# A change to a kernel

A Trainium2 kernel in raw Bass. Each change is traced through the code before it is run; then its result is given, and at the end why.

## The inputs

From the reference program:

~~~python
kernel_name = 'mk_gnn_ffn_d2_gnn_r8_1ed52c'
~~~

The reference program's inputs, by name, type and shape:

~~~text
x: float32 [6250, 256]
src: int32 [106250]
dst: int32 [106250]
edge_weight: float32 [106250]
L0_gnn_W6: float32 [256, 256]
L0_gnn_b6: float32 [256]
L0_gnn_W7: float32 [256, 256]
L0_gnn_b7: float32 [256]
L0_gnn_Wp: float32 [256, 256]
L0_gnn_bp: float32 [256]
L0_ffn_Wr: float32 [256, 8]
L0_ffn_br: float32 [8]
L0_ffn_W1: float32 [8, 256, 512]
L0_ffn_b1: float32 [8, 512]
L0_ffn_W2: float32 [8, 512, 256]
L0_ffn_b2: float32 [8, 256]
L0_ffn_gamma: float32 [256]
L0_ffn_beta: float32 [256]
L1_gnn_W1: float32 [256, 256]
L1_gnn_b1: float32 [256]
L1_gnn_W2: float32 [256, 256]
L1_gnn_b2: float32 [256]
L1_ffn_gate_w: float32 [256, 8]
L1_ffn_gate_b: float32 [8]
L1_ffn_w1: float32 [8, 256, 1024]
L1_ffn_b1: float32 [8, 1024]
L1_ffn_w2: float32 [8, 1024, 256]
L1_ffn_b2: float32 [8, 256]
~~~

## The kernel

This version passes the check below. Parts that the changes do not touch are left out, as marked.

~~~python
import concourse.bass as bass
from concourse import mybir
from contextlib import ExitStack
N = 6250
D = 256
NE = 106250
P = 128
NT = -(-N // P)
NP = NT * P
LAST = N - (NT - 1) * P
U = 7
VR = 4
RL = 4 * U
GROUPS = ((0, 2), (2, 4), (4, 5), (5, 6), (6, 7))
NI = NT // U
KC = D // P
ROW1 = D + 4
Q = 4
RS_ = 8
PX = (NT - 1) * D // (Q * ROW1)
ROUND = RS_ + PX
PXT = -(-PX * Q * ROW1 // D)
NB = -(-NE // (P * P))
NC = -(-(-(-NE // P)) // 16) * 16
NGR = NC // Q
AHEAD = 4
BEHIND = 5
W = 64
LOW = 64
HIGH = NP // LOW
NPW = NP + W
# ... lines 32 to 36 left out
NG = -(-NE // (P * P)) * P // Q
BK = 4
# ... lines 39 to 45 left out
HALF = (CAP + 1) // 2
DUMP = E1 * CAP
CLEAR = -(-DUMP // (16 * P))
# ... lines 49 to 54 stand in the diff
    def __init__(self, sem, base=0):
        self.sem, self.base, self.k, self.i, self.per = sem, base, 0, None, 0
    def tell(self, ins, n=1):
# ... lines 58 to 60 left out
    def now(self, back=0):
        v = self.base + self.k - back
# ... lines 63 to 71 left out
def gnn_ffn(nc, x, src, dst, edge_weight, W6, b6, W7, b7, Wp, bp, Wr, br, W1a, b1a, W2a, b2a, gamma, beta,
            G1, g1, G2, g2, gate_w, gate_b, w1, b1, w2, b2, out):
    f32, i32, u32, i16, bf16 = (mybir.dt.float32, mybir.dt.int32, mybir.dt.uint32, mybir.dt.int16, mybir.dt.bfloat16)
    ALU, ACT, AX, ENG = mybir.AluOpType, mybir.ActivationFunctionType, mybir.AxisListType, mybir.EngineType
    def ts(t, w):
        return bass.ds(t * w, w)
# ... lines 78 to 80 left out
    tab2 = nc.dram_tensor("tab2", [NP, D], f32).ap()
# ... lines 82 to 89 left out
    with ctx:
        def sb(name, shape, dt=f32):
            return ctx.enter_context(nc.sbuf_tensor(name, shape, dt))
        def sem(name):
            return ctx.enter_context(nc.semaphore(name))
        X = sb("X", [P, NT * D])
        ACC = sb("ACC", [P, (NT + 1) * D])
        WORK = sb("WORK", [P, 14912])
# ... lines 98 to 101 left out
        XIN = sb("XIN", [P, U * D])
        XT = sb("XT", [P, U * D])
        WA = sb("WA", [P, KC * D])
        WBC = sb("WBC", [P, 2 * KC * D])
        BA = sb("BA", [P, D])
        BB = sb("BB", [P, D])
        BC = sb("BC", [P, D])
        GAM = sb("GAM", [P, D])
        BET = sb("BET", [P, D])
        IDN = sb("IDN", [P, P])
# ... lines 112 to 118 stand in the diff
        IOTA = sb("IOTA", [P, P], i16)
        VALID = sb("VALID", [P, NT])
        MV = sb("MV", [P, NT * 2])
        RS = sb("RS", [P, NT])
        SD = sb("SD", [P, NT])
        DINV = sb("DINV", [P, NT])
# ... lines 125 to 144 left out
        ZERO = sb("ZERO", [P, 1])
# ... lines 146 to 157 left out
        PSA = ctx.enter_context(nc.psum_tensor("PSA", [P, 8 * 512], f32))
        PS = [PSA[:, b * 512:(b + 1) * 512] for b in range(8)]
# ... lines 160 to 188 left out
        SEL = [v[:, k * Q * P:(k + 1) * Q * P] for v, n in ((XIN, 3), (XT, 2)) for k in range(n)]
# ... lines 190 to 197 left out
        EXF = XIN[0:1, 2 * NG:3 * NG + 1]
        SPT = XIN[0:1, 2 * EC - NG:2 * EC].bitcast(i32)
        INT, PART = XIN[:, 0:EC].bitcast(i32), XT[:, 0:EC]
        TT = WORK[:, 0:2 * U * D]
        TU = WORK[:, 2 * U * D:3 * U * D]
        H7T = [WORK[:, 5376 + k * KC * GT:5376 + (k + 1) * KC * GT] for k in range(2)]
        HID = [XIN, XT]
        RUN, RSM = [XIN[:, k * D:(k + 1) * D] for k in range(2)], XIN[:, 2 * D:2 * D + NT]
# ... lines 206 to 211 stand in the diff
        XT0 = WORK[:, 4096:4096 + KC * GT]
        H0 = WORK[:, 5888:5888 + 2 * FC0 * GT]
        B2P = ACC[:, 0:2 * D]
        H1 = WORK[:, 0:FC1 * CAP]
        XT1 = WORK[:, 7824:7824 + KC * CAP]
        YS = WORK[:, 9780:9780 + 2 * RB * D]
        W1L = ACC[:, 0:2 * KC * F1]
        W2L = ACC[:, 4096:4096 + 2 * FC1 * D]
# ... lines 220 to 239 left out
        s_pad, s_const = sem("pads_set"), sem("constants_ready")
        s_x, s_e, s_w, s_par = sem("x_loaded"), sem("edges_loaded"), sem("weights_loaded"), sem("parameters_loaded")
# ... lines 242 to 247 left out
        s_deg, s_cnt, s_root = sem("degrees_ready"), sem("counts_ready"), sem("count_roots_ready")
# ... lines 249 to 252 left out
        s_dost, s_accz, s_zf = sem("degree_column_stored"), sem("sums_cleared"), sem("slots_cleared")
# ... lines 254 to 257 left out
        s_mm, s_od, s_stg = sem("product_ready"), sem("product_taken"), sem("tile_stored")
        s_st = [sem(f"stores_of_batch_{k}") for k in range(2)]
        s_put = sem("tile_staged")
        s_free, s_tick = sem("groups_summed"), sem("ticks")
        s_row = [sem(f"rows_gathered_{q}") for q in range(RS_)]
        s_rx = [sem(f"first_rows_gathered_{q}") for q in range(PX)]
        s_sel, s_mx = sem("selection_ready"), sem("selection_more")
        s_p, s_pe = sem("sums_ready"), sem("sums_more")
        s_vx, s_sums = sem("further_window_steps"), sem("layer_summed")
        s_ri, s_rr = sem("wide_group_indices"), sem("wide_group_rows")
        s_rp, s_rs = sem("wide_group_products"), sem("wide_group_roots")
# ... lines 269 to 275 stand in the diff
        s_nrv = sem("length_scales_ready")
        s_tt, s_ft = sem("sums_transposed"), sem("transposed_sums_copied")
        s_mean, s_rl, s_e1, s_x1 = sem("mean_ready"), sem("route_logits"), sem("exp_input"), sem("exp_done")
# ... lines 279 to 300 left out
        TAB1, TAB2, TAB3, TAB4 = range(4)
# ... lines 302 to 315 left out
        def wait_rows(engine, layer, g):
            if in_x(layer, g):
                engine.wait_ge(s_rx[slot_of(layer, g)], 16 * Q * (g // ROUND + 1))
            else:
                engine.wait_ge(s_row[slot_of(layer, g)], 16 * Q * (turn_of(layer, g) // RS_ + 1))
# ... lines 321 to 324 left out
        def by_block(v):
            return v.rearrange("p (c n) -> p c n", c=KC)
        def window_count(engine, g):
            return nc.values_load_multi_w_load_instructions(
                EXTRA[0:1, bass.ds(g, 1)], engines=(engine,), min_val=0, max_val=NP // W,
                skip_runtime_bounds_check_because="a count of windows of nodes")[1][0]
        def stage(t):
            s = t % (2 * U)
            return TT[:, s * D:(s + 1) * D]
        def sums(t):
# ... lines 335 to 340 stand in the diff
            return PS[t % BK][:, 0:D]
        def slot_6(t):
            return PS[t % 3][:, 0:DG]
        def slot_n(n):
            return PS[4 + n % 2][:, 0:D]
        def slot_g(n):
            return PS[6][:, n * EM:(n + 1) * EM]
        def gate_of(j):
            return PS[3]
        def counts_of(v, j):
            first, end = GROUPS[j]
# ... lines 352 to 372 left out
        def _(sp):
# ... lines 374 to 382 left out
            def store_table(k, tab):
                for i in range(NI):
                    b = i % 2
                    for u in range(U):
                        t = U * i + u
# ... lines 388 to 397 stand in the diff
            sp.dma_start(WA[:, :].rearrange("p (k d) -> p k d", k=KC),
                         W6.rearrange("(k p) d -> p k d", p=P)).then_inc(s_w, 16)
            for sb_t, dr in ((BA, b6), (BC, bp), (GAM, gamma), (BET, beta)):
                sp.dma_start(sb_t[:, :], dr.rearrange("(a d) -> a d", a=1).to_broadcast([P, D])).then_inc(s_par, 16)
            sp.dma_start(GBS[:, :], gate_b.rearrange("(a d) -> a d", a=1).to_broadcast([P, E1])).then_inc(s_par, 16)
            sp.dma_start(WRS[:, :].rearrange("p (k e) -> p k e", k=KC),
                         Wr.rearrange("(k p) e -> p k e", p=P)).then_inc(s_par, 16)
            sp.dma_start(GWS[:, :].rearrange("p (k e) -> p k e", k=KC)[:, :, 0:E1],
                         gate_w.rearrange("(k p) e -> p k e", p=P)).then_inc(s_par, 16)
            sp.dma_start(SM[0:1, 8:8 + E0], br.rearrange("(a e) -> a e", a=1)).then_inc(s_par, 16)
            with nc.allow_non_contiguous_dma(reason="256 elements, once"):
                sp.dma_start(B7C[:, :], b7.rearrange("(c p) -> p c", p=P)).then_inc(s_par, 16)
            store_table(TAB1, tab1)
            sp.wait_ge(s_deg, 1)
            sp.dma_start(tab1_v[:, :, D:ROW1], DOX[:, :].rearrange("p (h c) -> p h c", c=4)).then_inc(s_dost, 16)
            sp.wait_ge(s_const, 14)
            for k in range(CLEAR):
                sp.dma_start(slots_x[k * 16 * P:(k + 1) * 16 * P, :].rearrange("(t p) d -> p t d", p=P),
                             FILL[:, :].rearrange("p (a d) -> p a d", a=1).to_broadcast([P, 16, ROW1])).then_inc(s_zf, 16)
# ... lines 417 to 420 left out
            sp.wait_ge(s_din, 1)
            sp.dma_start(degrees_d, DEGROW[:, 0:NP]).then_inc(s_cst, 16)
            sp.wait_ge(s_cst, 16)
            sp.dma_start(DIB[:, 0:NP], degrees_d[0:1, :].to_broadcast([P, NP])).then_inc(s_dibd, 16)
            with nc.allow_non_contiguous_dma(reason="6272 elements, once"):
                sp.dma_start(CNT[:, :], degrees_d[1:2, :].rearrange("a (t p) -> p (a t)", p=P)).then_inc(s_cld, 16)
# ... lines 427 to 437 stand in the diff
                skip_runtime_bounds_check_because="an argmax over the experts")
            for k, e in enumerate(chosen):
                sp.dma_start(W1S[:, k * KC * F0:(k + 1) * KC * F0].rearrange("p (k f) -> p k f", k=KC),
# ... lines 441 to 444 left out
            for k, e in enumerate(chosen):
                sp.dma_start(W2S[:, k * FC0 * D:(k + 1) * FC0 * D].rearrange("p (k f) -> p k f", k=FC0),
                             W2a[bass.ds(e, 1), :, :].rearrange("e (k p) f -> p (e k) f", p=P)).then_inc(s_fl, 16)
                sp.dma_start(B2P[:, k * D:(k + 1) * D], b2a[bass.ds(e, 1), :].to_broadcast([P, D])).then_inc(s_fl, 16)
# ... lines 449 to 451 left out
            for sb_t, dr in ((BA, g1), (BB, g2)):
                sp.dma_start(sb_t[:, :], dr.rearrange("(a d) -> a d", a=1).to_broadcast([P, D])).then_inc(s_w2, 16)
            store_table(TAB3, tab3)
            store_table(TAB4, tab4)
            def load_expert(e):
# ... lines 457 to 461 left out
                sp.dma_start(B2L[k][:, :], b2[e:e + 1, :].to_broadcast([P, D])).then_inc(s_lw[k], 16)
# ... lines 463 to 470 left out
            sp.wait_ge(s_tt, 4 * NT)
# ... lines 472 to 486 left out
        def _(po):
            for tile, value in ((IDN, 0.0), (ONE, 1.0), (EPSL, EPS_LN), (EPSD, EPS_DEG), (ZERO, 0.0), (VALID, 1.0)):
                po.memset(tile[:, :], value).then_inc(s_const, 1)
            po.memset(FILL[:, 0:D], 0.0).then_inc(s_const, 1)
            po.memset(FILL[:, D:ROW1], float(N)).then_inc(s_const, 1)
            po.memset(DIB_END, 0.0).then_inc(s_const, 1)
            po.memset(GWS[:, :].rearrange("p (k e) -> p k e", k=KC)[:, :, E1:EM], -1.0 / D).then_inc(s_const, 1)
            po.iota(IOTA[:, :], pattern=[[1, P]], base=0, channel_multiplier=0).then_inc(s_const, 1)
            po.wait_ge(s_const, 11)
            po.affine_select(out=IDN[:, :], in_=IDN[:, :], compare_op=ALU.not_equal, fill=1.0, base=0,
                             pattern=[[-1, P]], channel_multiplier=1).then_inc(s_const, 1)
            po.affine_select(out=TRI[:, :], in_=FILL[:, 0:P], compare_op=ALU.is_ge, fill=-1.0, base=0,
# ... lines 499 to 504 stand in the diff
                    if layer == 0 and g == ROUND:
                        po.wait_ge(s_din, 1)
                        po.memset(SDG, 0.0).then_inc(s_sz, 1)
                    if in_x(layer, g):
                        if g >= ROUND:
                            po.wait_ge(s_free, 4 + g - ROUND + 1)
                    elif m >= RS_:
                        po.wait_ge(s_free, 4 + group_of_turn(m - RS_) + 1)
                    if layer == 0 and 2 <= g < ROUND:
                        po.wait_ge(s_dp, RS_ * (g - 1))
# ... lines 515 to 521 left out
            def hold(semaphore, value):
                po.wait_ge(semaphore, value)
                po.sem_inc(s_tick, 1)
            turn = po.alloc_register("wide_turn")
            po.reg_mov(turn, 1)
            def gather_wide(tab, width):
                with po.If(window_count(ENG.Pool, NG) > 0):
                    with po.Fori(0, NGR) as g:
                        with po.If(window_count(ENG.Pool, g) > 0):
                            hold(s_ri, po.snap(turn))
                            for k in range(Q):
                                po.indirect_dma_start(
                                    out=ROWS[k][:, 0:width], out_offset=None, in_=tab[:, :],
                                    in_offset=bass.IndirectOffsetOnAxis(ap=IDX[:, k:k + 1].bitcast(u32), axis=0))\
                                    .then_inc(s_rr, 16)
                            po.reg_add(turn, turn, 1)
                        po.nop()
# ... lines 539 to 549 stand in the diff
            po.wait_ge(s_es, 1)
            for b in range(NBT):
                if b >= 2:
                    po.wait_ge(s_hp, b - 1)
# ... lines 554 to 557 left out
                last.then_inc(s_hg, 1)
            table_stored(TAB1)
            po.wait_ge(s_dost, 16)
# ... lines 561 to 568 stand in the diff
            gather_edges(2, tab3, D)
            gather_wide(tab3, D)
            table_stored(TAB4)
            po.iota(NIDI.bitcast(i32), pattern=[[P, NT]], base=0, channel_multiplier=1).then_inc(s_nid, 1)
            po.iota(E8I.bitcast(i32), pattern=[[0, NT], [1, E1]], base=0, channel_multiplier=0).then_inc(s_nid, 1)
# ... lines 574 to 608 left out
        def _(pe):
            pe.wait_ge(s_const, 14)
# ... lines 611 to 635 left out
            for g in range(NGR):
                k, n = divmod(g, RS_)
                if not n and k >= 4:
                    pe.wait_ge(s_da, RS_ * (k - 3))
# ... lines 640 to 643 left out
                if n == RS_ - 1:
                    last.then_inc(s_dp, RS_)
            pe.wait_ge(s_span, 1)
            wide = pe.alloc_register("wide_degrees")
            pe.reg_mov(wide, 1)
            with pe.If(window_count(ENG.PE, NG) > 0):
                with pe.Fori(0, NGR) as g:
                    extra = window_count(ENG.PE, g)
                    with pe.If(extra > 0):
                        with pe.Fori(0, extra):
                            pe.wait_ge(s_dmx, pe.snap(wide))
                            degree_sums(PS[1][0:2, 0:W], EWX, SDG).then_inc(s_dpe, 1)
# ... lines 656 to 659 left out
            more, turn = pe.alloc_register("more_windows"), pe.alloc_register("wide_rows")
# ... lines 661 to 677 left out
            def gate_node(n):
                if n < NT + KC:
                    pe.wait_ge(s_lc, n + 1)
                for c in range(KC):
                    last = pe.matmul(slot_g(n), XG[n % 2][:, c * P:(c + 1) * P] if n < NT + KC else ONE[:, :],
                                     GWS[:, c * EM:(c + 1) * EM], start=(c == 0), stop=(c == KC - 1))
                last.then_inc(s_gate, 1)
            def gate_step(g):
                n, turn = divmod(g, 3)
                if turn == 1 and n < NT + KC:
# ... lines 688 to 693 stand in the diff
                    if layer == 0:
                        pe.wait_ge(s_scl, g + 1)
                    else:
                        pe.wait_ge(s_sel, NGR * (layer - 1) + g + 1)
# ... lines 698 to 704 stand in the diff
                            pe.wait_ge(s_rr, pe.snap(turn))
                            pe.nop()
                            pe.reg_add(turn, turn, 16 * Q)
                            with pe.Fori(0, extra):
                                pe.wait_ge(s_mx, pe.snap(more))
# ... lines 710 to 715 stand in the diff
                if t >= turned(n):
                    pe.wait_ge(s_ft, NT * n + t - turned(n) + 1)
                for c in range(KC):
                    last = pe.transpose(slot_f(t, n)[:, c * P:(c + 1) * P], sums(t)[:, c * P:(c + 1) * P], IDN[:, :])
                last.then_inc(s_tt, 1)
            def tile_products(w, used, taken, n):
                for t in range(BK - 1):
                    turn_sums(t, n)
                for t in range(NT):
                    if t + BK - 1 < NT:
                        turn_sums(t + BK - 1, n)
                    pe.wait_ge(s_ft, NT * n + t + 1)
                    if t >= BK:
                        pe.wait_ge(taken, t - BK + 1)
                    for c in range(KC):
                        last = pe.matmul(slot_p(t), FT[t % BK][:, c * P:(c + 1) * P], w[:, c * D:(c + 1) * D],
# ... lines 732 to 740 stand in the diff
                for n in range(4 * i, 4 * i + 4):
                    hf, fo = n // 2 % 2, n % 2
                    if n >= 3:
                        pe.wait_ge(s_h7, n - 2)
                    for c in range(KC):
                        last = pe.matmul(PS[n % 3][:, 0:GT // 2], WB[:, c * D + fo * P:c * D + (fo + 1) * P],
# ... lines 747 to 776 left out
            pe.wait_ge(s_par, 144)
# ... lines 778 to 823 left out
            pe.matmul(PS[7][:, 0:2], ONE[0:1, :], SM[0:1, 120:122], start=True, stop=True).then_inc(s_wabp, 1)
# ... lines 825 to 847 left out
            for t in range(NT):
                if t + BK - 1 < NT:
                    turn_sums(t + BK - 1, 3)
                pe.wait_ge(s_ft, NT * 3 + t + 1)
# ... lines 852 to 908 left out
        def _(ac):
# ... lines 910 to 913 left out
            ac.dma_start(X[:, 0:full * D].rearrange("p (t d) -> p t d", d=D),
                         x[0:full * P, :].rearrange("(t p) d -> p t d", p=P)).then_inc(s_x, 16)
            ac.dma_start(X[0:LAST, full * D:NT * D], x[full * P:N, :]).then_inc(s_x, 16)
            ac.wait_ge(s_const, 14)
# ... lines 918 to 922 left out
            def normalise_first(t):
                if t >= 2 * U and t % U == 0:
                    ac.wait_ge(s_stg, t - U)
                ac.activation(stage(t), X[:, t * D:(t + 1) * D], ACT.Identity, bias=NMR[:, t:t + 1],
                              scale=RS[:, t:t + 1]).then_inc(s_put, 1)
# ... lines 928 to 953 left out
            def scale_selection(g):
                ac.wait_ge(s_nm, g + 1)
                for j in range(Q):
                    part = SEL[g % NS][:, j * P:(j + 1) * P]
                    last = ac.activation(part, part, ACT.Copy, scale=NRM[:, Q * g + j:Q * g + j + 1])
                last.then_inc(s_scl, 1)
# ... lines 960 to 965 stand in the diff
                scale_selection(g)
            for g in range(NGR):
                if g + 3 < NGR:
# ... lines 969 to 974 stand in the diff
                with ac.Fori(0, NGR) as g:
                    with ac.If(window_count(ENG.Activation, g) > 0):
                        ac.wait_ge(s_rp, ac.snap(turn))
                        ac.activation(DRT[:, 0:Q], PRD[:, 0:Q], ACT.Sqrt, bias=EPSD[:, :]).then_inc(s_rs, 1)
# ... lines 979 to 999 stand in the diff
                    ac.wait_ge(s_u3, 4 * (i - 1))
                for u in range(U):
                    copy_turned(by_block(SFT[i % 2])[:, :, u * P:(u + 1) * P], U * i + u, 1)
            for i in range(2):
                copy_batch(i)
            for n in range(4 * NI):
# ... lines 1006 to 1009 left out
                ac.activation(H7T[i % 2][:, fo * GT + hf * (GT // 2):fo * GT + (hf + 1) * (GT // 2)],
                              PS[n % 3][:, 0:GT // 2], ACT.Relu, bias=B7C[:, fo:fo + 1]).then_inc(s_h7, 1)
# ... lines 1012 to 1029 left out
            def gelus(i):
                for q in range(NU):
                    fe, hf = q // 2, q % 2
                    ac.wait_ge(s_up, NU * i + q + 1)
                    ac.activation(H0[:, fe * GT + hf * (GT // 2):fe * GT + (hf + 1) * (GT // 2)],
                                  PS[q % 4][:, 0:GT // 2], ACT.Gelu, bias=B1S[:, fe:fe + 1]).then_inc(s_hid, 1)
# ... lines 1036 to 1063 left out
            def stage_scaled(t):
# ... lines 1065 to 1067 left out
                ac.activation(sums(t), HID[i % 2][:, u * D:(u + 1) * D], ACT.Copy, scale=NRV[:, t:t + 1])\
                    .then_inc(s_put, 1)
# ... lines 1070 to 1102 left out
            for n in range(NT + KC):
# ... lines 1104 to 1106 left out
                ac.activation(XG[n % 2], slot_n(n), ACT.Copy).then_inc(s_lc, 1)
            ac.wait_ge(s_gate, NT + KC + 1)
            ac.activation(LG, PS[6][:, 0:NT * EM], ACT.Copy).then_inc(s_lc, 1)
            for c in range(KC):
                ac.activation(WG[:, c * DG + D:(c + 1) * DG], slot_g(NT + c), ACT.Copy).then_inc(s_lc, 1)
            ac.activation(GSUM[:, :], slot_g(NT + KC), ACT.Copy).then_inc(s_lc, 1)
# ... lines 1113 to 1149 left out
        def _(ve):
            def settle():
                ve.wait_ge(s_dv, dve.now())
            def hold(semaphore, value):
                ve.wait_ge(semaphore, value)
                ve.sem_inc(s_tick, 1)
# ... lines 1156 to 1174 left out
            ve.sem_inc(s_free, 4)
# ... lines 1176 to 1181 left out
            ve.tensor_reduce(TEMP[:, NB:2 * NB], df3, AX.X, ALU.max).then_inc(s_meta, 1)
# ... lines 1183 to 1200 left out
            ve.wait_ge(s_const, 14)
# ... lines 1202 to 1224 left out
            for b in range(NBT):
# ... lines 1226 to 1231 left out
                if b == FIRST:
                    ve.wait_ge(s_x, 32)
# ... lines 1234 to 1245 left out
            ve.tensor_copy(DOX[:, :].rearrange("p (h c) -> p h c", c=4)[:, :, 0:1],
                           PS[0][0:LOW, 0:HIGH].rearrange("p (h a) -> p h a", a=1)).then_inc(s_deg, 1)
            ve.wait_ge(s_metal, 16)
            step(ve.tensor_reduce(GMIN, META[:, 0:EC].rearrange("p (g k) -> p g k", k=Q), AX.X, ALU.min))
            step(ve.tensor_reduce(GMAX, META[:, EC:2 * EC].rearrange("p (g k) -> p g k", k=Q), AX.X, ALU.max))
            settle()
            step(ve.tensor_copy(BASE[:, :], GMIN[0:1, :]))
            step(ve.tensor_tensor(EXF[:, 0:NG], GMAX[0:1, :], GMIN[0:1, :], ALU.subtract))
            settle()
            step(ve.tensor_reduce(EXF[:, NG:NG + 1], EXF[:, 0:NG], AX.X, ALU.max))
            dst_4 = DST[:, :].rearrange("p (g k) -> p g k", k=Q)
# ... lines 1257 to 1265 stand in the diff
                ve.reg_mov(r, value)
                return r
            z, zd, zx, zr, zw = (register(name, value) for name, value in (
                ("more_windows", 1), ("more_degrees", 1), ("window_steps", 0), ("wide_turn", 1), ("wide_rows", 16 * Q)))
            zx_next = ve.alloc_register("next_upper_tile")
            zu, zl = ve.alloc_register("upper_tile"), ve.alloc_register("lower_tile")
# ... lines 1272 to 1329 left out
            def chained(ins):
                ins.then_inc(s_vx, 1)
                ve.reg_add(zx, zx, 1)
# ... lines 1333 to 1340 stand in the diff
                            base = a_node(first_node(g))
                            chained(ve.tensor_copy(IDX[:, :], edges(SRC, g)))
                            ve.sem_inc(s_ri, 1)
                            if not layer:
                                wide_norms(g, base, extra)
                            chained(ve.tensor_copy(DRX[:, :], edges(DST, g)))
                            up, low = nc.values_load_multi_w_load_instructions(
                                SPOT[0:1, bass.ds(2 * g, 2)], engines=(ENG.DVE,), min_val=0, max_val=NT * D,
# ... lines 1349 to 1351 left out
                            with ve.Fori(0, extra) as e:
                                chained(ve.tensor_scalar(DRX[:, :], DRX[:, :], float(P), None, ALU.subtract))
                                chained(place(SELX, DRX[:, :]))
                                if layer < 2:
                                    chained(weight_places(SELX, g))
                                ve.sem_inc(s_mx, 1)
                                hold(s_pe, ve.snap(z))
                                ve.reg_add(z, z, 1)
                                ve.reg_add(zu, zu, D)
                                chained(add_half(0, True, a_tile(ve.snap(zl))))
                                chained(add_half(0, False, a_tile(ve.snap(zu))))
                                ve.reg_mov(zx_next, zl)
# ... lines 1364 to 1369 stand in the diff
                d = DIE[:, 0:Q]
                chained(select(SELD, edges(REL, g)))
                chained(degrees_of(DEGS, SELD, base))
                chained(sum_of(d, DEGS))
                chained(ve.tensor_copy(DRX[:, :], edges(REL, g)))
                with ve.Fori(0, extra) as e:
                    chained(ve.tensor_scalar(DRX[:, :], DRX[:, :], float(W), None, ALU.subtract))
# ... lines 1377 to 1383 left out
                ve.sem_inc(s_rp, 1)
# ... lines 1385 to 1398 left out
            def sum_weighted():
# ... lines 1400 to 1417 left out
                for g in range(NGR):
# ... lines 1419 to 1431 left out
                    if n < NGR:
                        step(degrees_of(DEGS, SELD, window_of(n)))
                        step(place(SEL[n % NS], edges(DST, n)))
# ... lines 1435 to 1437 left out
                    step(add_sums(g % 4, spot))
                    settle()
                    if n < NGR:
# ... lines 1441 to 1447 stand in the diff
                        for j in range(Q):
                            c = Q * g + j
                            last = ve.tensor_scalar(SEL[g % NS][:, j * P:(j + 1) * P], PLACES, DST[:, c:c + 1],
                                                    NRM[:, c:c + 1], ALU.is_equal, ALU.mult)
                        last.then_inc(s_sel, 1)
                    else:
                        place(SEL[g % NS], edges(DST, g)).then_inc(s_sel, 1)
                number_places()
                for g in range(AHEAD):
                    load_spots(g)
# ... lines 1458 to 1463 stand in the diff
                        load_spots(g + AHEAD)
                        choose(g + AHEAD)
                    between(g)
                    ve.wait_ge(s_free, 4 + NGR * layer + g + 1)
                wide_groups(layer)
# ... lines 1469 to 1476 left out
            def wide_degrees():
                with ve.If(window_count(ENG.DVE, NG) > 0):
                    with ve.Fori(0, NGR) as g:
                        extra = window_count(ENG.DVE, g)
                        with ve.If(extra > 0):
                            base = a_node(first_node(g))
                            chained(ve.tensor_copy(EWX[:, :], EWO[:, bass.ds(2 * Q * g, 2 * Q)]))
                            chained(ve.tensor_copy(DRX[:, :], edges(REL, g)))
                            with ve.Fori(0, extra) as e:
                                chained(ve.tensor_scalar(DRX[:, :], DRX[:, :], float(W), None, ALU.subtract))
                                chained(select(SDG[:, 0:Q * W], DRX[:, :]))
                                ve.sem_inc(s_dmx, 1)
# ... lines 1489 to 1493 left out
            ve.wait_ge(s_accz, 1)
            for b in range(RS_):
                degree_selection(b).then_inc(s_sd, 1)
            for g in range(NGR):
                k, n = divmod(g, RS_)
                load_window(g)
                if not n:
                    ve.wait_ge(s_dp, g + RS_)
                if g:
                    ve.wait_ge(s_da, g)
                add_degrees(PS[1 + k % 4][0:2, n * W:(n + 1) * W], window_of(g)).then_inc(s_da, 1)
                if n % 2 and g // 2 + RS_ < NGR // 2:
                    degree_selection(g // 2 + RS_).then_inc(s_sd, 1)
            ve.wait_ge(s_da, NGR)
            wide_degrees()
            ve.sem_inc(s_din, 1)
# ... lines 1510 to 1527 left out
            step(ve.scalar_tensor_tensor(DST[:, :], PART, float(P), DST[:, :], ALU.mult, ALU.add))
            settle()
            ve.wait_ge(s_dibd, 16)
            sum_weighted()
# ... lines 1532 to 1549 stand in the diff
            def scales_of_rows(i):
                ve.wait_ge(s_sb, NI + i + 1)
                step(ve.reciprocal(RS[:, U * i:U * (i + 1)], SD[:, U * i:U * (i + 1)]))
                settle()
# ... lines 1554 to 1600 left out
            ve.tensor_reduce(NEG, RSM, AX.X, ALU.add).then_inc(s_run, 1)
            ve.wait_ge(s_tot, 1)
            ve.tensor_scalar(MNT[:, :], PS[5][:, 0:KC], 1.0 / N, None, ALU.mult).then_inc(s_mean, 1)
# ... lines 1604 to 1644 left out
            def feed(i):
                for u in range(U):
                    t = U * i + u
                    ve.tensor_scalar(slot(HID[i % 2], u), X[:, t * D:(t + 1) * D], MV[:, 2 * t:2 * t + 1],
                                     RS[:, t:t + 1], ALU.subtract, ALU.mult).then_inc(s_xin, 1)
            feed(0)
            ve.tensor_tensor(row(112), row(111), row(110), ALU.subtract).then_inc(s_e1, 1)
# ... lines 1652 to 1709 left out
            def stage_third(i):
# ... lines 1711 to 1716 left out
                for t in range(U * i, U * (i + 1)):
                    ve.tensor_scalar(sums(t), X[:, t * D:(t + 1) * D], MV[:, 2 * t:2 * t + 1], RSD[:, t:t + 1],
                                     ALU.subtract, ALU.mult).then_inc(s_put, 1)
# ... lines 1720 to 1738 left out
            def begin_node(t):
                if t < NT:
                    x_t = X[:, t * D:(t + 1) * D]
                    ve.scalar_tensor_tensor(x_t, x_t, OPR[:, t:t + 1], BB[:, :], ALU.mult, ALU.add).then_inc(s_xn, 1)
            ve.wait_ge(s_put, NT * (TAB3 + 1))
            sum_edges(2, begin_node)
            def copy_turned(t):
                ve.wait_ge(s_tt, 2 * NT + t + 1)
                if t >= BK:
                    ve.wait_ge(s_u5, t - BK + 1)
                ve.tensor_copy(FT[t % BK], slot_f(t, 2)).then_inc(s_ft, 1)
            def hidden(t):
                i, u = t // U, t % U
                if i >= 2:
                    ve.wait_ge(s_put, NT * TAB4 + t - 2 * U + 1)
# ... lines 1754 to 1756 left out
            def length_scales(i):
# ... lines 1758 to 1763 left out
                ve.tensor_tensor(nr, nr, DINV[:, U * i:U * (i + 1)], ALU.mult).then_inc(s_nrv, 1)
# ... lines 1765 to 1773 left out
            ve.wait_ge(s_put, NT * (TAB4 + 1))
# ... lines 1775 to 1800 left out
            def choose(j):
# ... lines 1802 to 1815 left out
                ve.tensor_tensor(ta, lg, spread(MX, t0, t1), ALU.subtract).then_inc(s_ei, 1)
# ... lines 1817 to 1912 left out
            for e in range(E1):
                k = e % 2
                tokens_of(e)
                for r in range(RB):
# ... lines 1917 to 1920 left out
                    ve.tensor_tensor(y, PS[BK + r % BK][0:rows, 0:D], B2L[k][0:rows, :], ALU.add).then_inc(s_1y, 1)
# ... lines 1922 to 1934 left out
                    ve.tensor_tensor(y, XIN[0:rows, n % U * D:(n % U + 1) * D], c, ALU.add).then_inc(s_sum, 1)
# ... lines 1936 to 1954 left out
~~~

## The check

Each version is built for the chip and then run in the instruction-level simulator with its race detector on. The run must end, and the outputs must be finite and agree with the reference within bounds. A version can fail by a data race, a semaphore race, a deadlock, NaN or inf, wrong values, a read of memory that it has not written, or a refusal by the build. The simulator fills memory that was never written with NaN and refuses most reads of bytes that still belong to an earlier tile. The race detector takes semaphore waits and drains, with what follows from them, as order. Queue order serves between TensorE's matmuls and transposes, except in the row-tile case below; on another engine it does not order a compute instruction's write after an earlier compute instruction's read, whatever the distance. It also counts as data races, when nothing orders them, two engines on one PSUM bank and 32-partition quadrant, reads included; two matmuls from different row tiles of one tiling mode into one bank and quadrant; and two Pool instructions in which different Q7 cores both read or both write the same 16 partitions, the cores being counted from each operand's start partition. A wait on an engine's compute instruction covers its earlier compute instructions. Most reads of SBUF or PSUM bytes last written under another tensor's name are refused, padding included.

## Change 1, to the kernel above

~~~diff
--- before.py
+++ after.py
@@ -49,6 +49,11 @@
 GT = U * P
 EM = E1 + 1
 DG = D + EM
+DONE = [max(0, ((g - 7) * 242) >> 10) for g in range(NGR)]
+READY = [min([g for g in range(NGR) if DONE[g] > t], default=NGR) for t in range(NT)]
+TAIL = min(t for t in range(NT) if READY[t] + AHEAD >= NGR)
+EARLY = {READY[t] + AHEAD: t for t in range(TAIL)}
+assert len(EARLY) == TAIL and NT - TAIL == 3 and READY[TAIL - 1] + AHEAD + 2 == NGR
 EPS_LN = 1e-5
 EPS_DEG = 1e-12
 class Count:
@@ -112,7 +117,7 @@
         ONE = sb("ONE", [P, P])
         TRI = sb("TRI", [P, P])
         BASE = sb("BASE", [1, NG], i32)
-        EXTRA = sb("EXTRA", [1, NG + 1], i32)
+        EXTRA = sb("EXTRA", [1, NG + 2], i32)
         EWX = sb("EWX", [P, 2 * Q])
         SPOT = sb("SPOT", [1, 2 * NG], i32)
         IDX = sb("IDX", [P, Q], i32)
@@ -206,6 +211,12 @@
         RSL, NEG = XIN[:, 3 * D:3 * D + 1], XIN[:, 3 * D + 1:3 * D + 2]
         SFT = [WORK[:, 8960 + k * KC * GT:8960 + (k + 1) * KC * GT] for k in range(2)]
         FT = [WORK[:, 8960 + k * D:8960 + (k + 1) * D] for k in range(BK)]
+        FT0 = [XT[:, 2 * Q * P + k * D:2 * Q * P + (k + 1) * D] for k in range(2)]
+        STAGED = [XIN[:, 3 * Q * P:3 * Q * P + D], BB[:, :], SEL[4][:, 0:D]]
+        REDO, REDO_T, REDO_Y = FT0[0], FT0[1], STAGED[0]
+        BOUND = WORK[0:1, RS_ * Q * ROW1 + NPW:RS_ * Q * ROW1 + NPW + NGR]
+        LATE = WORK[0:1, RS_ * Q * ROW1 + NPW + NGR:RS_ * Q * ROW1 + NPW + NGR + 2]
+        assert RS_ * Q * ROW1 + NPW + NGR + 2 <= 14912
         XG = [WORK[:, RS_ * Q * ROW1 + k * D:RS_ * Q * ROW1 + (k + 1) * D] for k in range(2)]
         W1S = WORK[:, 0:2 * KC * F0]
         W2S = WORK[:, 2048:2048 + 2 * FC0 * D]
@@ -269,7 +280,7 @@
         s_span = sem("windows_ready")
         s_prd, s_dr = sem("degree_products_ready"), sem("degree_roots_ready")
         s_nm, s_scl = sem("norms_ready"), sem("selection_scaled")
-        s_u2, s_a2 = sem("second_product"), sem("second_product_biased")
+        s_u2, s_rd = sem("second_product"), sem("rows_redone")
         s_u3, s_h7, s_d3, s_a3 = sem("third_up"), sem("third_hidden"), sem("third_product"), sem("third_added")
         s_xn, s_xb = sem("node_sums_begun"), sem("node_sums_biased")
         s_u5, s_a5, s_u6, s_a6 = sem("fifth_product"), sem("fifth_taken"), sem("sixth_product"), sem("sixth_added")
@@ -335,6 +346,14 @@
             return ACC[:, t * D:(t + 1) * D]
         def turned(n):
             return 2 if n == 1 else BK
+        def early_f(t):
+            return PS[4 if t <= TAIL else t - TAIL - 1][:, 0:D]
+        def early_p(t):
+            return PS[5 if t <= TAIL else t - TAIL + 1][:, 0:D]
+        def staged(t):
+            return STAGED[t % 2 if t < TAIL + 2 else 2]
+        def stores_before(k, b):
+            return 16 * sum(((NT + 1 - b) // 2 if j == TAB2 else U * (4, 3)[b]) for j in range(k))
         def slot_f(t, n):
             return PS[8 - turned(n) + t % turned(n)][:, 0:D]
         def slot_p(t):
@@ -388,10 +407,33 @@
                         sp.wait_ge(s_put, NT * k + t + 1)
                         sp.dma_start(tab[t * P:(t + 1) * P, 0:D], sums(t) if k >= TAB3 else stage(t)).then_inc(s_st[b], 16)
                     if i:
-                        sp.wait_ge(s_st[1 - b], 16 * U * ((4, 3)[1 - b] * k + (i - 1) // 2 + 1))
+                        sp.wait_ge(s_st[1 - b], stores_before(k, 1 - b) + 16 * U * ((i - 1) // 2 + 1))
                         sp.sem_inc(s_stg, U)
-                sp.wait_ge(s_st[0], 16 * U * 4 * (k + 1))
+                sp.wait_ge(s_st[0], stores_before(k, 0) + 16 * U * 4)
                 sp.sem_inc(s_stg, U)
+            def tile_landed(k, t):
+                sp.wait_ge(s_st[t % 2], stores_before(k, t % 2) + 16 * (t // 2 + 1))
+                sp.sem_inc(s_stg, 1)
+            def store_tiles(k, tab):
+                for t in range(NT):
+                    if 2 <= t <= TAIL:
+                        tile_landed(k, t - 2)
+                    if t == TAIL:
+                        tile_landed(k, t - 1)
+                    sp.wait_ge(s_put, NT * k + t + 1)
+                    sp.dma_start(tab[t * P:(t + 1) * P, 0:D], staged(t)).then_inc(s_st[t % 2], 16)
+                for t in range(TAIL, NT):
+                    tile_landed(k, t)
+            redone = sp.alloc_register("redone_rows")
+            sp.reg_mov(redone, 1)
+            def store_redone(tab):
+                with sp.If(window_count(ENG.SP, NG + 1) > 0):
+                    with sp.Fori(0, NT) as t:
+                        sp.wait_ge(s_rd, sp.snap(redone))
+                        sp.sem_inc(s_tick, 1)
+                        sp.dma_start(tab[ts(t, P), 0:D], REDO_Y).then_inc(s_rs, 16)
+                        sp.reg_add(redone, redone, 1)
+                    sp.nop()
             sp.wait_ge(s_metad, 32)
             sp.dma_start(META.rearrange("p (r c) -> p r c", r=2),
                          meta_d.rearrange("(a r) c -> a r c", a=1).to_broadcast([P, 2, EC])).then_inc(s_metal, 16)
@@ -427,11 +469,12 @@
             sp.wait_ge(s_free, 4 + 2 * ROUND)
             sp.dma_start(X[:, 0:PXT * D].rearrange("p (t d) -> p t d", d=D),
                          x[0:PXT * P, :].rearrange("(t p) d -> p t d", p=P)).then_inc(s_x, 16)
+            store_tiles(TAB2, tab2)
+            store_redone(tab2)
             sp.wait_ge(s_sums, 1)
             for sb_t, dr in ((WB, W7), (WC, Wp)):
                 sp.dma_start(sb_t.rearrange("p (k d) -> p k d", k=KC),
                              dr.rearrange("(k p) d -> p k d", p=P)).then_inc(s_w, 16)
-            store_table(TAB2, tab2)
             sp.wait_ge(s_ex, 1)
             _, chosen = nc.values_load_multi_w_load_instructions(
                 EXI[0:1, 0:2], engines=(ENG.SP,), min_val=0, max_val=E0 - 1,
@@ -499,6 +542,7 @@
                              pattern=[[1, P]], channel_multiplier=-1).then_inc(s_const, 1)
             po.affine_select(out=VALID[:, NT - 1:NT], in_=VALID[:, NT - 1:NT], compare_op=ALU.is_ge, fill=0.0,
                              base=LAST - 1, pattern=[[0, 1]], channel_multiplier=-1).then_inc(s_const, 1)
+            po.iota(BOUND.bitcast(i32), pattern=[[242, NGR]], base=-7 * 242, channel_multiplier=0).then_inc(s_const, 1)
             def gather_edges(layer, tab, width):
                 for g in range(NGR):
                     m = turn_of(layer, g)
@@ -539,11 +583,6 @@
                     po.nop()
             def table_stored(k):
                 po.wait_ge(s_stg, NT * (k + 1))
-            def clear_behind(products):
-                for i in range(NI):
-                    po.wait_ge(products, U * (i + 1))
-                    end = U * (i + 1) if i < NI - 1 else NT + 1
-                    po.memset(ACC[:, U * i * D:end * D], 0.0).then_inc(s_accz, 1)
             po.memset(EWO[:, :], 1.0).then_inc(s_ewo, 1)
             po.memset(DEGROW, 0.0).then_inc(s_accz, 1)
             po.wait_ge(s_slo, 1)
@@ -561,8 +600,8 @@
             po.wait_ge(s_span, 1)
             gather_edges(0, tab1, ROW1)
             gather_wide(tab1, ROW1)
-            clear_behind(s_tt)
             table_stored(TAB2)
+            po.wait_ge(s_sums, 1)
             gather_edges(1, tab2, D)
             gather_wide(tab2, D)
             table_stored(TAB3)
@@ -688,6 +727,34 @@
                     turn_node(n)
                 if turn == 2 and 2 <= n < NT + KC + 3:
                     gate_node(n - 2)
+            def early_turn(t):
+                pe.wait_ge(s_free, 4 + READY[t])
+                if 0 < t <= TAIL:
+                    pe.wait_ge(s_ft, t)
+                for c in range(KC):
+                    last = pe.transpose(early_f(t)[:, c * P:(c + 1) * P], sums(t)[:, c * P:(c + 1) * P], IDN[:, :])
+                last.then_inc(s_tt, 1)
+            def second_product(into, turned_rows):
+                pe.matmul(into, ONE[0:1, :], BA[0:1, :], start=True, stop=False)
+                for c in range(KC):
+                    last = pe.matmul(into, turned_rows[:, c * P:(c + 1) * P], WA[:, c * D:(c + 1) * D],
+                                     start=False, stop=(c == KC - 1))
+                return last
+            def early_product(t):
+                pe.wait_ge(s_ft, t + 1)
+                if 0 < t <= TAIL:
+                    pe.wait_ge(s_put, NT * TAB2 + t)
+                second_product(early_p(t), FT0[t % 2]).then_inc(s_u2, 1)
+            def redo_second():
+                with pe.Fori(0, NT):
+                    pe.wait_ge(s_mx, pe.snap(more))
+                    for c in range(KC):
+                        last = pe.transpose(PS[0][:, c * P:(c + 1) * P], REDO[:, c * P:(c + 1) * P], IDN[:, :])
+                    last.then_inc(s_pe, 1)
+                    pe.reg_add(more, more, 1)
+                    pe.wait_ge(s_mx, pe.snap(more))
+                    second_product(PS[1][:, 0:D], REDO_T).then_inc(s_pe, 1)
+                    pe.reg_add(more, more, 1)
             def sum_edges(layer):
                 for g in range(NGR):
                     wait_rows(pe, layer, g)
@@ -698,7 +765,16 @@
                     product(SEL[g % NS], rows_of(layer, g), g % 4).then_inc(s_p, 1)
                     if layer == 3:
                         gate_step(g)
-                with pe.If(window_count(ENG.PE, NG) > 0):
+                    if layer == 0 and g in EARLY:
+                        early_turn(EARLY[g])
+                    if layer == 0 and g - 1 in EARLY:
+                        early_product(EARLY[g - 1])
+                if layer == 0:
+                    for t in range(TAIL, NT):
+                        early_turn(t)
+                    for t in range(TAIL, NT):
+                        early_product(t)
+                with pe.If(window_count(ENG.PE, NG + (layer == 0)) > 0):
                     with pe.Fori(0, NGR) as g:
                         extra = window_count(ENG.PE, g)
                         with pe.If(extra > 0):
@@ -710,6 +786,8 @@
                                 product(SELX, ROWS[0:Q], 0).then_inc(s_pe, 1)
                                 pe.reg_add(more, more, 1)
                         pe.nop()
+                    if layer == 0:
+                        redo_second()
                     pe.nop()
                 pe.wait_ge(s_sums, layer + 1)
             def turn_sums(t, n):
@@ -732,9 +810,9 @@
                                          start=(c == 0), stop=(c == KC - 1))
                     last.then_inc(used, 1)
             pe.wait_ge(s_span, 1)
+            pe.wait_ge(s_par, 144)
             sum_edges(0)
-            tile_products(WA, s_u2, s_a2, 0)
-            pe.wait_ge(s_a2, NT)
+            pe.wait_ge(s_put, NT * (TAB2 + 1))
             sum_edges(1)
             def third_up(i):
                 pe.wait_ge(s_ft, NT + U * (i + 1))
@@ -960,6 +1038,16 @@
             def copy_turned(into, t, n):
                 ac.wait_ge(s_tt, NT * n + t + 1)
                 ac.activation(into, by_block(slot_f(t, n)), ACT.Copy).then_inc(s_ft, 1)
+            def copy_early(t):
+                ac.wait_ge(s_tt, t + 1)
+                if t >= 2:
+                    ac.wait_ge(s_u2, t - 1)
+                ac.activation(FT0[t % 2], early_f(t), ACT.Copy).then_inc(s_ft, 1)
+            def rectify(t):
+                ac.wait_ge(s_u2, t + 1)
+                if 2 <= t < TAIL + 2:
+                    ac.wait_ge(s_stg, NT * TAB2 + t - 1)
+                ac.activation(staged(t), early_p(t), ACT.Relu).then_inc(s_put, 1)
             for g in range(3):
                 roots(g)
             for g in range(2):
@@ -969,6 +1057,15 @@
                     roots(g + 3)
                 if g + 2 < NGR:
                     scale_selection(g + 2)
+                if g in EARLY:
+                    copy_early(EARLY[g])
+                if g - 2 in EARLY:
+                    rectify(EARLY[g - 2])
+            rectify(TAIL - 1)
+            for t in range(TAIL, NT):
+                copy_early(t)
+            for t in range(TAIL, NT):
+                rectify(t)
             turn = ac.alloc_register("wide_turn")
             ac.reg_mov(turn, 1)
             with ac.If(window_count(ENG.Activation, NG) > 0):
@@ -979,21 +1076,12 @@
                         ac.reg_add(turn, turn, 1)
                     ac.nop()
                 ac.nop()
+            ac.wait_ge(s_sums, 1)
+            for first, end in ((0, U), (U, NT + 1)):
+                ac.activation(ACC[:, first * D:end * D], ZERO[:, :].to_broadcast([P, (end - first) * D]), ACT.Copy)\
+                    .then_inc(s_accz, 1)
             ac.wait_ge(s_cnt, 1)
             ac.activation(DINV[:, :], CNT[:, :], ACT.Sqrt).then_inc(s_root, 1)
-            for m in range(NT + BK - 1):
-                if m < NT:
-                    if m >= BK:
-                        ac.wait_ge(s_u2, m - BK + 1)
-                    copy_turned(by_block(FT[m % BK]), m, 0)
-                t = m - BK + 1
-                if t < 0:
-                    continue
-                i = t // U
-                ac.wait_ge(s_a2, t + 1)
-                if i >= 2:
-                    ac.wait_ge(s_stg, NT * TAB2 + U * (i - 1))
-                ac.activation(stage(t), TU[:, t % U * D:(t % U + 1) * D], ACT.Relu).then_inc(s_put, 1)
             ac.wait_ge(s_par, 144)
             def copy_batch(i):
                 if i >= 2:
@@ -1257,9 +1345,10 @@
             step(ve.tensor_tensor(REL.rearrange("p (g k) -> p g k", k=Q), dst_4,
                                   GMIN.rearrange("p (g a) -> p g a", a=1).to_broadcast([P, NG, Q]), ALU.subtract))
             settle()
-            step(ve.tensor_copy(EXTRA[:, :], EXF))
-            settle()
-            ve.tensor_scalar(EXTRA[:, :], EXTRA[:, :], 6, None, ALU.arith_shift_right).then_inc(s_span, 1)
+            extra = EXTRA[:, 0:NG + 1]
+            step(ve.tensor_copy(extra, EXF))
+            settle()
+            ve.tensor_scalar(extra, extra, 6, None, ALU.arith_shift_right).then_inc(s_span, 1)
             ve.wait_ge(s_span, 1)
             def register(name, value):
                 r = ve.alloc_register(name)
@@ -1333,8 +1422,26 @@
                 hold(s_vx, ve.snap(zx))
             def window_of(g):
                 return firsts[g // RS_][g % RS_]
+            def redo_second():
+                with ve.Fori(0, NT) as t:
+                    chained(ve.tensor_copy(REDO, ACC[:, ts(t, D)]))
+                    ve.sem_inc(s_mx, 1)
+                    hold(s_pe, ve.snap(z))
+                    ve.reg_add(z, z, 1)
+                    chained(ve.tensor_copy(REDO_T, PS[0][:, 0:D]))
+                    ve.sem_inc(s_mx, 1)
+                    hold(s_pe, ve.snap(z))
+                    ve.reg_add(z, z, 1)
+                    chained(ve.tensor_scalar(REDO_Y, PS[1][:, 0:D], 0.0, None, ALU.max))
+                    ve.sem_inc(s_rd, 1)
+                    ve.reg_add(zr, zr, 15)
+                    hold(s_rs, ve.snap(zr))
+                    ve.reg_add(zr, zr, 1)
             def wide_groups(layer):
-                with ve.If(window_count(ENG.DVE, NG) > 0):
+                with ve.If(window_count(ENG.DVE, NG + (layer == 0)) > 0):
+                    if layer == 0:
+                        ve.wait_ge(s_put, NT * (TAB2 + 1))
+                        ve.wait_ge(s_stg, NT * (TAB2 + 1))
                     with ve.Fori(0, NGR) as g:
                         extra = window_count(ENG.DVE, g)
                         with ve.If(extra > 0):
@@ -1364,6 +1471,8 @@
                                 ve.reg_mov(zl, zu)
                                 ve.reg_mov(zu, zx_next)
                         ve.nop()
+                    if layer == 0:
+                        redo_second()
                     ve.nop()
                 ve.sem_inc(s_sums, 1)
             def wide_norms(g, base, extra):
@@ -1441,7 +1550,27 @@
                         step(sum_of(quad(DIE, n), DEGS))
                     ve.sem_inc(s_free, 1)
                     settle()
+                    if g == RS_:
+                        look_for_late_groups()
                 wide_groups(0)
+            def look_for_late_groups():
+                ve.wait_ge(s_const, 15)
+                bound = BOUND.bitcast(i32)
+                step(ve.tensor_scalar(bound, bound, 10, None, ALU.arith_shift_right))
+                step(ve.tensor_copy(LATE[:, 1:2], EXTRA[:, NG:NG + 1]))
+                settle()
+                step(ve.tensor_scalar(BOUND, bound, float(P), None, ALU.mult))
+                settle()
+                step(ve.tensor_tensor(BOUND, BOUND, BASE[:, 0:NGR], ALU.subtract))
+                settle()
+                step(ve.tensor_reduce(LATE[:, 0:1], BOUND, AX.X, ALU.max))
+                settle()
+                step(ve.tensor_scalar(LATE[:, 0:1], LATE[:, 0:1], 0.0, None, ALU.is_gt))
+                settle()
+                step(ve.tensor_tensor(LATE[:, 0:1], LATE[:, 0:1], LATE[:, 1:2], ALU.max))
+                settle()
+                step(ve.tensor_copy(EXTRA[:, NG + 1:NG + 2], LATE[:, 0:1]))
+                settle()
             def sum_edges(layer, between):
                 def choose(g):
                     if layer == 1:
@@ -1458,6 +1587,8 @@
                     choose(g)
                 for g in range(NGR):
                     spot = spots_of(g)
+                    if layer == 1 and not g:
+                        ve.wait_ge(s_accz, 3)
                     ve.wait_ge(s_p, NGR * layer + g + 1)
                     add_sums(g % 4, spot).then_inc(s_free, 1)
                     if g + AHEAD < NGR:
@@ -1532,18 +1663,13 @@
             ve.wait_ge(s_par, 144)
             ve.wait_ge(s_cld, 16)
             ve.tensor_scalar(CNT[:, :], CNT[:, :], 1.0, 1e-12, ALU.add, ALU.max).then_inc(s_cnt, 1)
-            ve.wait_ge(s_root, 1)
-            step(ve.reciprocal(DINV[:, :], DINV[:, :]))
-            for t in range(NT):
-                ve.wait_ge(s_u2, t + 1)
-                if t >= U:
-                    ve.wait_ge(s_put, NT * TAB2 + t - U + 1)
-                ve.tensor_tensor(TU[:, t % U * D:(t % U + 1) * D], slot_p(t), BA[:, :], ALU.add).then_inc(s_a2, 1)
             def add_bias(t):
                 if t < NT:
                     x_t = X[:, t * D:(t + 1) * D]
                     step(ve.tensor_tensor(x_t, x_t, BC[:, :], ALU.add))
-            ve.wait_ge(s_accz, 1 + NI)
+                if t == NT:
+                    ve.wait_ge(s_root, 1)
+                    step(ve.reciprocal(DINV[:, :], DINV[:, :]))
             ve.wait_ge(s_x, 48)
             sum_edges(1, add_bias)
             summed = []
~~~

### Trace

1. Hunks in the diff's order.
 - Constants: `DONE`, `READY`, `TAIL`, `EARLY`.
 - `EXTRA` gains one element.
 - New views: `FT0` (XT), `STAGED` (XIN, BB, SEL[4]), `BOUND` and `LATE` (WORK row 0).
 - `s_a2` goes and `s_rd` comes.
 - Helpers `early_f`/`early_p` use PS[4] and PS[5], with PS[0..3] for the tail; `stores_before` counts stores.
 - SP: `tile_landed`, `store_tiles`, `store_redone`; TAB2 is stored before `s_sums`.
 - Pool: an iota into `BOUND`; `clear_behind` goes; a wait on `s_sums` comes.
 - PE: early transposes and products inside layer 0, and `redo_second`.
 - ACT: `copy_early`, `rectify`, and clears of ACC; the old TAB2 loop goes.
 - DVE: `redo_second`, `look_for_late_groups`, `wait_ge(s_accz, 3)`; the bias loop goes.

2. Constants. NT = 49, NC = 832, NGR = 208. READY[0] = 12 (5*242 = 1210). READY[45] = 202 (195*242 >> 10 = 46), READY[46] = 206, READY[47] = READY[48] = 208. The first t with READY + 4 >= 208 is 46, so TAIL = 46. Then 49 - 46 = 3 and 202 + 4 + 2 = 208, so the assert's last two conditions hold.

3. Can an early transpose read a tile that DVE still writes? `early_turn(t)` waits `s_free` >= 4 + READY[t], and `ve.sem_inc(s_free, 1)` follows a `settle()` after `add_sums`. Later groups must start at tile t+1 or above. A group holds 512 edges, about 30.1 nodes at 17 edges a node, against a bound of 30.25 nodes a group less seven groups. That leaves roughly 185 nodes of margin for evenly spread sorted edges. The input distribution is left out, so this is likely rather than proved.

4. PSUM. PS[4]: `early_turn(t)` waits `s_ft` >= t, so the copy of t-1 is over. PS[5]: `early_product(t)` waits `s_put` >= 49 + t, so `rectify(t-1)` is over. Tail tiles 47 and 48 use PS[0], PS[1] and PS[2], PS[3], after `s_free` >= 212, when every group's product has been read. Layer 1 starts on PE after `s_put` >= 98, which covers ACT's reads. The bank hand-offs hold.

5. FT0 is XT[1024:1536], beyond SEL[3] and SEL[4] in XT[0:1024]. `copy_early(t)` waits `s_u2` >= t-1, so product t-2 has finished with that slot. ACT reaches `copy_early(45)` at g = 206, calls `rectify(44)` at g = 204 and `rectify(45)` after the loop. PE needs `s_put` only up to t-1 each time. No cycle appears.

6. Staging slots. `rectify(t)` for 2 <= t < 48 waits `s_stg` >= 49 + t - 1, that is, tile t-2 landed. SP at t = 2 calls `tile_landed(k, 0)` before waiting for `s_put` 52, which frees `rectify(2)`. At t = 46 it calls `tile_landed` for 44 and 45, freeing `rectify(46)` (94) and `rectify(47)` (95). Tile 48 goes to SEL[4], last read by group 204. Layer 1 rewrites SEL[4] only after its group 0, whose gather follows the full `s_stg` count. The bytes and progress are sound.

7. Does each wait on `s_st` have only the stores it names in flight? The issue line is `sp.dma_start(..., staged(t)).then_inc(s_st[t % 2], 16)`. For t = 2 the wait is for tile 0 on `s_st[0]`, before tile 2 is issued. At t = 20 tile 18 is waited for first. At t = 46 tiles 44 and 45 are waited for first. So far, at most one store per semaphore is in flight.

8. The last trips differ. At t = 47 and t = 48 neither `if 2 <= t <= TAIL` nor `if t == TAIL` holds. Tile 47 goes out on `s_st[1]`, where 45 has landed. Tile 48 goes out on `s_st[0]`, while tile 46, also on `s_st[0]`, has not been waited for.
 Only then comes `for t in range(TAIL, NT): tile_landed(k, t)`. The first wait is `s_st[0]` >= 448 + 16*24 = 832. Before the two stores the semaphore stands at 448 + 16*23 = 816, and after both at 848.

9. Could another line order tile 46's landing before tile 48's issue? SP waits `s_put` >= 98, given by `rectify(48)`. That waits only for `s_u2` >= 49, since `2 <= t < TAIL + 2` excludes 48. `rectify(47)` waits for `s_stg` 95, which is tile 45. PE's tail waits concern `s_free`, `s_ft` and `s_put`. None depends on tile 46's store.
 One queue does not help: the Trainium skill's DMA page says completion is not FIFO per issuing engine, and that two DMAs in flight on one semaphore let the later one's early increments fill the earlier one's count. So the wait for 832 can be met by a mixture of tile 46's and tile 48's increments. The old `store_table` waited only for complete batches, with the other batch on the other semaphore.

10. Does that mixture damage data? The next wait on `s_st[0]` is 848, which needs both stores, and Pool needs `s_stg` = 98, raised only after it. Values survive, but the wait on 832 is still one that different increments can meet.

11. `look_for_late_groups`: `s_const` reaches 15 with the iota (11 + 3 + 1). WORK offset 8320 + 6336 = 14656, ending at 14866 <= 14912. Whether another early view uses that tail is in left-out lines. EXTRA[NG + 1] is settled at g = 8, long before PE, SP and DVE load it after tail waits.

12. ACC clears: ACT waits `s_sums` 1 after its own `rectify(48)`, so PE's transposes have ended. `s_accz` totals 1 + 2 = 3 and DVE waits for 3. `s_par` is 9 * 16 = 144 before PE reads BA. BB is reloaded with g2 after `store_tiles` has ended. The `s_w` wait for WA must lie in left-out lines. The redo path runs only on a late or wide input.

13. Weighing: the overlap of tiles 46 and 48 on `s_st[0]` occurs on every run, whatever the input, and no line orders it. The unseen WORK tail and edge spread are only possibilities. The forecast is that the detector reports a semaphore race at SP's wait for tile 46 of the second table.

Verdict before the run: it fails with a semaphore race (chance of passing: 24 in 100).

### Result

The version deadlocked.

~~~text
DeadlockException: Deadlock detected!
simulate(): machine quiescent with 33 timeline(s) still parked — deadlock:
  core 0 I-15392: parked on SemWait { wait: SyncWait { sync_type: semaphore, id: 184, ant_name: Some("selection_scaled"), wait_mode: sem_ge_imm, wait_value: Some(30), wait_reg: None }, receive_overhead_ns: 29 }
  core 0 I-1818: parked on SemWait { wait: SyncWait { sync_type: semaphore, id: 149, ant_name: Some("groups_summed"), wait_mode: sem_ge_imm, wait_value: Some(43), wait_reg: None }, receive_overhead_ns: 8 }
  core 0 I-208: parked on SemWait { wait: SyncWait { sync_type: semaphore, id: 149, ant_name: Some("groups_summed"), wait_mode: sem_ge_imm, wait_value: Some(42), wait_reg: None }, receive_overhead_ns: 0 }
  core 0 I-25400: parked on SemWait { wait: SyncWait { sync_type: semaphore, id: 145, ant_name: Some("tile_stored"), wait_mode: sem_ge_imm, wait_value: Some(50), wait_reg: None }, receive_overhead_ns: 8 }
[cut]
~~~

## Trying a fix

The `tile_stored` wait for 50 is `rectify(2)`: 49 + 2 - 1, so tile 0 must have landed. `READY[2]` is 20, so `EARLY` holds 24 and ACT calls `rectify(2)` at g = 26, after `scale_selection(28)`. That leaves `selection_scaled` at 29, while PE's group 29 waits for 30. SP, the only storer, stands at `groups_summed` >= 42, which is 4 + 2 * 19, and needs group 37 summed. The placement of `store_tiles` behind that wait closes the cycle. SP must store tiles while the early groups run; X is first needed at DVE's wait for `s_x` 48, likely its next reader, so the reload can follow. Separately, steps 8 to 10 hold: tile 48's increments are ordered neither after the wait for tile 46 nor after its increments, so that wait must precede the store.

~~~diff
--- before.py
+++ after.py
@@ -421,7 +421,9 @@
                     if t == TAIL:
                         tile_landed(k, t - 1)
+                    if t == NT - 1:
+                        tile_landed(k, t - 2)
                     sp.wait_ge(s_put, NT * k + t + 1)
                     sp.dma_start(tab[t * P:(t + 1) * P, 0:D], staged(t)).then_inc(s_st[t % 2], 16)
-                for t in range(TAIL, NT):
+                for t in range(TAIL + 1, NT):
                     tile_landed(k, t)
             redone = sp.alloc_register("redone_rows")
@@ -467,8 +469,8 @@
             with nc.allow_non_contiguous_dma(reason="6272 elements, once"):
                 sp.dma_start(CNT[:, :], degrees_d[1:2, :].rearrange("a (t p) -> p (a t)", p=P)).then_inc(s_cld, 16)
+            store_tiles(TAB2, tab2)
             sp.wait_ge(s_free, 4 + 2 * ROUND)
             sp.dma_start(X[:, 0:PXT * D].rearrange("p (t d) -> p t d", d=D),
                          x[0:PXT * P, :].rearrange("(t p) d -> p t d", p=P)).then_inc(s_x, 16)
-            store_tiles(TAB2, tab2)
             store_redone(tab2)
             sp.wait_ge(s_sums, 1)
~~~

SP reaches tile 0 before group 37, so `rectify(2)` gets its count of 50 and ACT goes on to scale group 29. The X reload still follows its `s_free` wait and still precedes DVE's wait for 48. Tile 46 is now awaited before tile 48 goes out, and `s_stg` still gains 49. What remains is a fault that the deadlock hid: the WORK bytes of `BOUND`, the wait that covers WA, or the redo path, all resting partly on left-out lines. Chance of passing: 72 in 100.

The patched version passed the check.

The run confirms that SP had to enter `store_tiles` before its wait for 42; the patched version was not run on a chip. The patch cures the cycle and gives up the overlap of the X reload with layer 0's groups. Placed after tile 6's store, where READY[6] = 37, the reload would keep it by the printed waits. That X has no earlier reader rests partly on left-out lines. No run tested the tile 46 hunk alone.

## Why change 1 failed

A wait that stands ahead of a signal on one queue delays the signal until it is met, so the awaited progress must be reachable without that signal. The code's order of waits decides this. In the earlier kernel the second table's stores followed layer 0, so the wait for the reload held nothing up. A chip would hang too: the Trainium skill's page on hangs lists unsatisfiable semaphore waits as a cause.

For the second fault, a store's increment that a wait for another store did not count is safe only when it is ordered after the wait or after the increments that were counted.

The trace in hindsight. Step 6 went wrong in the progress half of "The bytes and progress are sound". It read the calls inside `store_tiles` rightly, but assumed that SP enters `store_tiles` in time for `rectify(2)`. The unchanged line `sp.wait_ge(s_free, 4 + 2 * ROUND)`, printed just above the added call, was visited by no step, and ROUND was never computed. Step 5's "No cycle appears" covered only PE and ACT, leaving SP out. Setting 42 against the 32 that ACT's stall at `rectify(2)` permits shows the cycle before any run.

Step 13 therefore ranked wrongly: this stall comes at tile 2, long before tiles 46 and 48. The second fault in steps 8 to 10 does stand in the printed code, but the failing run stopped before it, so no run shows whether the detector would report it. The patched version no longer has it, since it waits for tile 46 before it issues tile 48.

To carry over. When a store loop moves earlier so that it feeds a running pipeline, compute every wait already standing before it on the issuing queue, and compare it with how far the pipeline can get before it needs the loop's first signal.
